# A change to a kernel

A Trainium2 kernel in raw Bass. Each change is traced through the code before it is run; then its result is given, and at the end why.

## The inputs

From the reference program:

~~~python
kernel_name = 'mk_gnn_preln_d2_gnn_r8_3482e6'
~~~

The reference program's inputs, by name, type and shape:

~~~text
x: float32 [6250, 512]
src: int32 [100000]
dst: int32 [100000]
edge_attr_4: float32 [100000, 4]
edge_attr_8: float32 [100000, 8]
L0_gnn_Wk: float32 [512, 256]
L0_gnn_bk: float32 [256]
L0_gnn_Wq: float32 [512, 256]
L0_gnn_bq: float32 [256]
L0_gnn_Wv: float32 [512, 256]
L0_gnn_bv: float32 [256]
L0_gnn_Wa: float32 [256, 512]
L0_gnn_ba: float32 [512]
L0_gnn_Wf: float32 [512, 512]
L0_gnn_bf: float32 [512]
L1_gnn_W_up0: float32 [128, 128]
L1_gnn_W_up1: float32 [128, 128]
L1_gnn_W_mlp1: float32 [8, 64]
L1_gnn_W_mlp2: float32 [64, 64]
L1_gnn_W_mlp3: float32 [64, 64]
L1_gnn_W_mlp4: float32 [64, 512]
L1_gnn_W_out0: float32 [256, 128]
L1_gnn_W_out1: float32 [256, 128]
~~~

## The kernel

This version passes the check below. Parts that the changes do not touch are left out, as marked.

~~~python
from contextlib import ExitStack
import concourse.bass as bass
from concourse import mybir
ALU = mybir.AluOpType
ACT = mybir.ActivationFunctionType
AX = mybir.AxisListType
F32 = mybir.dt.float32
F32R = mybir.dt.float32r
BF16 = mybir.dt.bfloat16
I32 = mybir.dt.int32
P = 128
D = 512
# ... lines 13 to 15 left out
MUL = 128
HID = 64
RB = 8
MW = 8 * MUL
U = 4
# ... lines 21 to 25 left out
SILU_2MOM = 1.679177
# ... lines 27 to 31 left out
def after(eng, sem, value):
    if not isinstance(value, int) or value > 0:
        eng.wait_ge(sem, value)
def held(eng, passed):
    eng.sem_inc(passed, 1)
def software_pipeline(eng, tiles, unroll, stages):
    rounds = tiles // unroll
    assert rounds > -(-max(lag for lag, _ in stages) // unroll)
    start = 1 + -(-max(lag for lag, _ in stages) // unroll)
    for t in range(start * unroll):
        for lag, stage in stages:
            if t >= lag:
                stage((t - lag) // unroll, (t - lag) % unroll)
    with eng.Fori(start, rounds) as i:
        for j in range(unroll):
            for lag, stage in stages:
                back = (j - lag) // unroll
                stage(i + back if back else i, (j - lag) % unroll)
    for t in range(rounds * unroll, tiles + max(lag for lag, _ in stages)):
        for lag, stage in stages:
            if t - lag < tiles:
                stage((t - lag) // unroll, (t - lag) % unroll)
def straight_pipeline(count, stages):
    for step in range(count + max(lag for lag, _ in stages)):
        for lag, stage in stages:
            if 0 <= step - lag < count:
                stage(step - lag)
# ... lines 59 to 64 left out
class Space:
    def __init__(self, nc, ctx, prefix):
        self.nc, self.ctx, self.prefix = nc, ctx, prefix
    def sb(self, name, shape, dt=F32):
        return self.ctx.enter_context(self.nc.sbuf_tensor(self.prefix + name, shape, dt))
    def ps(self, name, shape):
        return self.ctx.enter_context(self.nc.psum_tensor(self.prefix + name, shape, F32))
    def sem(self, name):
        return self.ctx.enter_context(self.nc.semaphore(self.prefix + name))
    def cleared_sem(self, name):
        return self.nc.alloc_semaphore(name=self.prefix + name)
def build_setup(nc, w, dram, n_rows, groups):
    half_groups = groups // 2
    with ExitStack() as ctx:
# ... lines 79 to 92 left out
        spans = s.sb("spans", [1, groups * U], I32)
# ... lines 94 to 105 left out
        def _(sync):
# ... lines 107 to 127 left out
            sync.dma_start(w["base"][:, :], dram["base"].to_broadcast([P, groups])).then_inc(base_in, 16)
            sync.dma_start(w["start"][:, :], dram["start"].to_broadcast([P, groups * U])).then_inc(base_in, 16)
# ... lines 130 to 132 left out
        def _(act):
# ... lines 134 to 138 left out
            for half in range(2):
                lo, hi = half * HID, (half + 1) * HID
                act.dma_start(mlp4[lo:hi, :], dram["L1_gnn_W_mlp4"]).then_inc(loaded, 16)
                act.dma_start(w["mlp1"][half * RB:(half + 1) * RB, lo:hi], dram["L1_gnn_W_mlp1"]).then_inc(loaded, 16)
                act.dma_start(w["mlp2"][lo:hi, lo:hi], dram["L1_gnn_W_mlp2"]).then_inc(loaded, 16)
                for copy in range(2):
                    act.dma_start(w["mlp3"][lo:hi, half, copy * HID:(copy + 1) * HID], dram["L1_gnn_W_mlp3"]).then_inc(loaded, 16)
            act.wait_ge(loaded, 16 * N_LOADED)
        @block.gpsimd
        def _(pool):
            pool.memset(w["mlp1"][:, :], 0.0).then_inc(cleared, 1)
            pool.memset(w["mlp2"][:, :], 0.0).then_inc(cleared, 1)
            pool.memset(w["mlp3"][:, :, :], 0.0).then_inc(cleared, 1)
# ... lines 152 to 162 left out
        def _(dve):
# ... lines 164 to 173 left out
            dve.tensor_tensor(from_base[:, :, :], least[:, :, :], group_base, ALU.subtract).then_inc(from_base_ready, 1)
            dve.wait_ge(from_base_ready, 1)
            dve.tensor_scalar(offset[:, :, :], from_base[:, :, :], float(P - SPAN), None, ALU.min).then_inc(offset_ready, 1)
# ... lines 177 to 180 left out
            dve.tensor_tensor(span_i[:, :, :], most[:, :, :], start[:, :, :], ALU.subtract).then_inc(span_ready, 1)
# ... lines 182 to 193 left out
            dve.tensor_tensor(w["wqkv_lo"][:, :, :], wqkv[:, :, :], w["wqkv_hi"][:, :, :].bitcast(F32), ALU.subtract)
            dve.tensor_tensor(w["mlp4_lo"][:, :], mlp4[:, :], w["mlp4_hi"][:, :].bitcast(F32), ALU.subtract)
            k = (SILU_2MOM / HID ** 0.5) / (2 * MUL) ** 0.5 / 10.0
            for c, factor in enumerate((k, k / 3.0 ** 0.5, k, k)):
                dve.tensor_scalar(w["wout"][:, c, :], wout[:, c, :], factor, None, ALU.mult)
def build_order(nc, w, dram, n_rows, n_edges):
    columns = n_edges // P
    groups = n_edges // (U * P)
    half_groups = groups // 2
    buckets = n_rows // BUCKET
    with ExitStack() as ctx:
# ... lines 205 to 226 left out
        spans = s.sb("spans", [1, groups], I32)
        widest = s.sb("widest", [1, 1])
        both = s.sb("both", [1, 1])
        ps_total = s.ps("ps_total", [P, buckets])
        ps_later = s.ps("ps_later", [P, buckets])
# ... lines 232 to 237 left out
        def _(sync):
# ... lines 239 to 246 left out
            sync.dma_start(w["src_base"][:, :], dram["src_base"].to_broadcast([P, groups])).then_inc(base_in, 16)
# ... lines 248 to 267 left out
        def _(dve):
# ... lines 269 to 274 left out
            for n in range(buckets):
                after(dve, counted, n - 1)
                dve.tensor_scalar(member[:, n % 2, :], bucket[:, :], float(n), None, ALU.is_equal, ALU.add,
# ... lines 278 to 283 left out
            dve.tensor_tensor(begin[:, :], upto[:, :], total[:, :], ALU.subtract).then_inc(begun, 1)
# ... lines 285 to 295 left out
            dve.tensor_tensor(span[:, :], of_edge[:, :, 1], of_edge[:, :, 0], ALU.subtract).then_inc(located, 1)
            dve.tensor_scalar(base[:, :], of_edge[:, :, 0], float(BUCKET), float(w["last_base"]), ALU.mult,
# ... lines 298 to 302 left out
            for n in range(buckets):
                after(dve, placed, n - 1)
                dve.tensor_scalar(member[:, n % 2, :], bucket[:, :], float(n), None, ALU.is_equal).then_inc(member_ready, 1)
# ... lines 306 to 314 left out
            dve.wait_ge(widest_ready, 1)
            dve.tensor_scalar(both[:, :], widest[:, :], float(SPAN // 2), w["widest"][:, 0:1], ALU.mult,
                              ALU.max).then_inc(widest_ready, 1)
            dve.wait_ge(widest_ready, 2)
            dve.tensor_scalar(w["wide"][:, :], both[:, :], float(SPAN), None, ALU.is_ge)
# ... lines 320 to 325 stand in the diff
        h = s.sb("h", [P, 2, D])
        hT_hi = s.sb("hT_hi", [P, 2, D], F32R)
        hT_lo = s.sb("hT_lo", [P, 2, D], F32R)
        q_out = s.sb("q_out", [P, 2, HD])
        kv_out = s.sb("kv_out", [P, 2, 2 * HD])
        stats = s.sb("stats", [P, 2, 6])
        mv = s.sb("mv", [P, 2, 2])
# ... lines 333 to 341 stand in the diff
        zeroed = s.sem("zeroed")
        (stats_ready, mv_ready, std_ready, rstd_ready, shift_ready, h_ready, xh_ready, turned, hi_ready, lo_ready,
         multiplied, q_ready, kv_ready) = (s.sem(n) for n in (
             "stats_ready", "mv_ready", "std_ready", "rstd_ready", "shift_ready", "h_ready", "xh_ready", "turned",
             "hi_ready", "lo_ready", "multiplied", "q_ready", "kv_ready"))
        dve_passed = s.sem("dve_passed")
        sorted_out = [s.sem(f"sorted_out{n}") for n in range(8)]
        block = ctx.enter_context(nc.Block())
        @block.sync
        def _(sync):
            def load(i, n):
                t, j = 4 * i + n, n % 2
                after(sync, xh_ready, t - 3)
# ... lines 355 to 359 left out
                sync.dma_start(dram["msg_rows_t"][t, :, :], w["zeros"][:, :]).then_inc(zeroed, 16)
            def store(i, n):
                t, j = 4 * i + n, n % 2
                after(sync, q_ready, t + 1)
                sync.dma_start(dram["q_tab_t"][t, :, :], q_out[:, j, :]).then_inc(out_q[j], 16)
# ... lines 365 to 370 stand in the diff
                sync.wait_ge(out_kv[j], 16 * tiles // 2)
        @block.vector
        def _(dve):
            def moments(i, n):
                t, j = 4 * i + n, n % 2
# ... lines 376 to 390 left out
            def subtract_high(i, n):
                t, j = 4 * i + n, n % 2
                dve.wait_ge(hi_ready, t + 1)
                after(dve, multiplied, t - 1)
                dve.tensor_tensor(hT_lo[:, j, :], ps_t[j][:, :], hT_hi[:, j, :].bitcast(F32),
                                  ALU.subtract).then_inc(lo_ready, 1)
            def add_bias(i, n):
                t, j = 4 * i + n, n % 2
                dve.wait_ge(multiplied, t + 1)
                after(dve, out_q[j], 16 * (2 * i + n // 2))
                dve.tensor_tensor(q_out[:, j, :], ps_q[j][:, :], w["bqkv"][:, 0:HD], ALU.add).then_inc(q_ready, 1)
                after(dve, out_kv[j], 16 * (2 * i + n // 2))
                dve.tensor_tensor(kv_out[:, j, :], ps_kv[j][:, :], w["bqkv"][:, HD:3 * HD],
                                  ALU.add).then_inc(kv_ready, 1)
            def add_residual(i, n):
                t, j = 4 * i + n, n % 2
# ... lines 407 to 412 stand in the diff
                t, j = 4 * i + n, n % 2
                act.wait_ge(mv_ready, t + 1)
                after(act, rstd_ready, t - 1)
                act.activation(std[:, j, :], mv[:, j, 1:2], ACT.Sqrt, bias=w["eps"][:, :]).then_inc(std_ready, 1)
            def normalise(i, n):
# ... lines 418 to 420 left out
                after(act, xh_ready, t - 1)
                act.activation(h[:, j, :], x[:, n, :], ACT.Relu, bias=shift[:, j, :],
                               scale=rstd[:, j, :]).then_inc(h_ready, 1)
            def copy_turned(i, n):
                t, j = 4 * i + n, n % 2
                act.wait_ge(turned, t + 1)
# ... lines 427 to 432 stand in the diff
                after(pool, sorted_out[t % 8], 16 * (t // 8))
                pool.indirect_dma_start(dram["record"], bass.IndirectOffsetOnAxis(ap=w["spot"][:, t:t + 1], axis=0),
                                        w["record"][:, t, :], None).then_inc(sorted_out[t % 8], 16)
            for n in range(8):
                pool.wait_ge(sorted_out[n], 16 * (columns // 8))
        @block.tensor
        def _(pe):
            def turn(i, n):
                t, j = 4 * i + n, n % 2
                pe.wait_ge(h_ready, t + 1)
                after(pe, lo_ready, t - 1)
                for c in range(D // P):
                    last = pe.transpose(ps_t[j][:, c * P:(c + 1) * P], h[:, j, c * P:(c + 1) * P], w["ident"][:, :])
                last.then_inc(turned, 1)
            def multiply(i, n):
                t, j = 4 * i + n, n % 2
                pe.wait_ge(lo_ready, t + 1)
                after(pe, q_ready, t - 1)
                after(pe, kv_ready, t - 1)
                for out, lo, hi in ((ps_q[j], 0, HD), (ps_kv[j], HD, 3 * HD)):
                    for c in range(D // P):
                        high, low = (part[:, j, c * P:(c + 1) * P] for part in (hT_hi, hT_lo))
                        w_high, w_low = (w[part][:, c, lo:hi] for part in ("wqkv_hi", "wqkv_lo"))
                        pe.matmul(out[:, :], high, w_high, start=(c == 0), stop=False)
                        pe.matmul(out[:, :], high, w_low, start=False, stop=False)
# ... lines 458 to 463 stand in the diff
    G2 = 2 * U
    with ExitStack() as ctx:
        s = Space(nc, ctx, "at_")
        recv = s.sb("recv", [P, 2, U], I32)
        send = s.sb("send", [P, 2, U], I32)
# ... lines 469 to 476 left out
        earlier = s.sb("earlier", [P, U, P])
# ... lines 478 to 488 left out
        ps_q = s.ps("ps_q", [P, 2, U, HD])
        ps_b = s.ps("ps_b", [P, U, D])
# ... lines 491 to 493 left out
        gathered = [s.sem(f"gathered{n}") for n in range(3)]
        record_in = [s.sem(f"record_in{n}") for n in range(4)]
        idx_in = record_in[0:2]
        window_in = [s.sem(f"window_in{n}") for n in range(3)]
        scattered = [s.sem(f"scattered{r}") for r in range(NREP)]
        (place_ready, same_ready, turned, near_t_ready, spread, prod_ready, score_ready, earlier_ready, rank_ready,
         first_ready, row_f_ready, row_ready, exp_ready, msg_ready, summed, sums_ready, passed) = (s.sem(n) for n in (
             "place_ready", "same_ready", "turned", "near_t_ready", "spread", "prod_ready", "score_ready",
             "earlier_ready", "rank_ready", "first_ready", "row_f_ready", "row_ready", "exp_ready",
             "msg_ready", "summed", "sums_ready", "passed"))
        block = ctx.enter_context(nc.Block())
        def scatters_done(eng, i, slot):
# ... lines 506 to 508 left out
            eng.wait_ge(scattered[r], 16 * ((G2 // NREP) * i + slot // NREP + 1))
        def sync_program(sync, windowed):
# ... lines 511 to 535 left out
            if windowed:
                straight_pipeline(groups, [(0, load_records), (1, load_window)])
            else:
                software_pipeline(sync, tiles, G2, [(0, load)])
        def pool_program(pool, windowed):
# ... lines 541 to 551 left out
            def scatter(i, slot):
                b, u = slot // U, slot % U
                r = slot % NREP
                k = G2 * i + slot
                pool.wait_ge(sums_ready, k + 1)
                after(pool, scattered[r], 16 * ((G2 // NREP) * i + slot // NREP))
# ... lines 558 to 573 left out
            if windowed:
                straight_pipeline(groups, [(0, gather_sorted), (2, add_window)])
                pool.wait_ge(scattered[0], 16 * groups)
            else:
                software_pipeline(pool, tiles, G2, [(0, gather), (10, scatter)])
                for r in range(NREP):
                    pool.wait_ge(scattered[r], 16 * tiles // NREP)
        def vector_program(dve, windowed):
            def attend(i, slot):
# ... lines 583 to 587 left out
                after(dve, summed, U * (g - 1))
# ... lines 589 to 591 left out
                dve.tensor_scalar(off[:, :], recv[:, b, :], w["spare_f"][:, 0:1], None, ALU.subtract).then_inc(place_ready, 1)
# ... lines 593 to 614 left out
                for u in range(U):
                    last = dve.tensor_tensor(
# ... lines 617 to 619 left out
                last.then_inc(msg_ready, 1)
            def find_near(g):
                dve.wait_ge(record_in[g % 4], 16 * (g // 4 + 1))
                after(dve, same_ready, g)
                dve.tensor_scalar(place[:, :], record[:, g % 4, :, 0], w["src_base"][:, g:g + 1], None,
                                  ALU.subtract).then_inc(place_ready, 1)
                dve.wait_ge(place_ready, g + 1)
                after(dve, summed, g - 2)
# ... lines 628 to 639 left out
            def weigh_values(g):
                b = g % 2
                dve.wait_ge(exp_ready, g + 1)
                after(dve, summed, g - 1)
# ... lines 644 to 646 left out
            if windowed:
                straight_pipeline(groups, [(1, score_edges), (0, find_near), (1, weigh_values)])
            else:
                software_pipeline(dve, tiles, G2, [(U, attend)])
        def scalar_program(act, windowed):
            def exponentials(i, slot):
# ... lines 653 to 657 left out
                after(act, summed, U * (g - 1))
                act.activation(m[:, b, :, HD:AW], score[:, b, :].rearrange("p (u h) -> p u h", h=H),
                               ACT.Exp, scale=float(DK) ** -0.5).then_inc(exp_ready, 1)
            def copy_sums(i, slot):
                b, u = slot // U, slot % U
                k = G2 * i + slot
                act.wait_ge(summed, k + 1)
# ... lines 665 to 670 left out
            def window_exponentials(g):
                act.wait_ge(score_ready, g + 1)
                after(act, summed, g - 1)
                act.activation(m[:, g % 2, :, HD:AW], score[:, g % 2, :].rearrange("p (u h) -> p u h", h=H),
                               ACT.Exp, scale=float(DK) ** -0.5).then_inc(exp_ready, 1)
            def copy_window(g):
                act.wait_ge(summed, g + 1)
                after(act, scattered[0], 16 * (g - 1))
                act.copy(sums[:, g % 2, 0, :], ps_window[g % 2]).then_inc(sums_ready, 1)
            if windowed:
                straight_pipeline(groups, [(1, window_exponentials), (2, copy_window), (0, copy_turned)])
            else:
                software_pipeline(act, tiles, G2, [(U, exponentials), (G2, copy_sums)])
        def tensor_program(pe, windowed):
            def add_up(i, slot):
                b, u = slot // U, slot % U
                g = 2 * i + b
                k = G2 * i + slot
# ... lines 689 to 692 left out
                pe.matmul(ps_sum[u], same[:, b, u, :], m[:, b, u, :], start=True, stop=True).then_inc(summed, 1)
            def turn_near(g):
                pe.wait_ge(same_ready, g + 1)
                after(pe, near_t_ready, g - 1)
                for u in range(U):
                    last = pe.transpose(ps_turned[g % 2][:, u * P:(u + 1) * P], near[:, g % 3, u, :], w["ident"][:, :])
                last.then_inc(turned, 1)
# ... lines 700 to 706 left out
            def add_window(g):
                pe.wait_ge(msg_ready, g + 1)
                after(pe, sums_ready, g - 1)
                for u in range(U):
                    last = pe.matmul(ps_window[g % 2], near[:, g % 3, u, :], m[:, g % 2, u, :],
                                     start=(u == 0), stop=(u == U - 1))
                last.then_inc(summed, 1)
            if windowed:
                straight_pipeline(groups, [(2, add_window), (1, spread_queries), (0, turn_near)])
            else:
                software_pipeline(pe, tiles, G2, [(G2, add_up)])
# ... lines 718 to 732 left out
def build_update(nc, w, dram, n_rows):
    tiles = n_rows // P
    with ExitStack() as ctx:
# ... lines 736 to 757 left out
        ps_a = s.ps("ps_a", [P, HD])
        ps_1 = [s.ps(f"ps_1{j}", [P, 4 * P]) for j in range(2)]
        ps_2 = [s.ps(f"ps_2{j}", [P, D]) for j in range(2)]
        ps_h = s.ps("ps_h", [P, D])
        ps_s = [s.ps(f"ps_s{j}", [P, D]) for j in range(2)]
        part_in = [s.sem(f"part_in{j}") for j in range(2)]
        out_s = [s.sem(f"out_s{j}") for j in range(2)]
        names = ("tot_ready", "empty_ready", "den_ready", "rden_ready", "a_ready", "a_turned", "aT_ready", "multiplied1",
                 "r1T_ready", "hi_ready", "lo_ready", "wf_split", "multiplied2", "dense_ready", "x2_ready", "stats_ready", "mv_ready", "std_ready",
                 "rstd_ready", "shift_ready", "h_ready", "h_turned", "hT_ready", "multiplied3", "s_ready")
        (tot_ready, empty_ready, den_ready, rden_ready, a_ready, a_turned, aT_ready, multiplied1, r1T_ready,
         hi_ready, lo_ready, wf_split, multiplied2, dense_ready, x2_ready, stats_ready, mv_ready, std_ready, rstd_ready, shift_ready, h_ready,
         h_turned, hT_ready, multiplied3, s_ready) = (s.sem(n) for n in names)
        dve_passed = s.sem("dve_passed")
        block = ctx.enter_context(nc.Block())
        @block.sync
        def _(sync):
# ... lines 775 to 783 left out
            software_pipeline(sync, tiles, 2, [(0, load), (12, store)])
# ... lines 785 to 787 left out
        def _(dve):
            dve.tensor_copy(wf_hi[:, :, :], w["wf"][:, :, :]).then_inc(wf_split, 1)
            dve.wait_ge(wf_split, 1)
            dve.tensor_tensor(wf_lo[:, :, :], w["wf"][:, :, :], wf_hi[:, :, :].bitcast(F32), ALU.subtract).then_inc(wf_split, 1)
            def subtract_high(i, j):
# ... lines 793 to 795 left out
                dve.tensor_tensor(r1T_lo[:, j, :, :], r1T[:, j, :, :], r1T_hi[:, j, :, :].bitcast(F32),
                                  ALU.subtract).then_inc(lo_ready, 1)
# ... lines 798 to 836 left out
            def copy_turned(i, j):
# ... lines 838 to 840 left out
                dve.tensor_copy(hT[:, j, :], ps_h[:, :]).then_inc(hT_ready, 1)
            software_pipeline(dve, tiles, 2, [(9, copy_turned), (6, scales), (0, normalise_sums), (3, subtract_high), (5, add_residual)])
        @block.scalar
        def _(act):
# ... lines 845 to 849 left out
            def relu1(i, j):
                t = 2 * i + j
                act.wait_ge(multiplied1, t + 1)
                after(act, lo_ready, t - 1)
# ... lines 854 to 866 left out
            def normalise(i, j):
# ... lines 868 to 870 left out
                act.activation(h[:, j, 0, :], w["xh"][:, t, 0:MUL], ACT.Relu, bias=shift[:, j, :],
                               scale=rstd[:, j, :]).then_inc(h_ready, 1)
                act.activation(h[:, j, 1:4, :], w["xh"][:, t, MUL:D].rearrange("p (u m) -> p m u", m=3), ACT.Relu,
                               bias=shift[:, j, :], scale=rstd[:, j, :]).then_inc(h_ready, 1)
            def copy_s(i, j):
# ... lines 876 to 878 left out
                act.mul(s_out[:, j, :], ps_s[j][:, :], float(MUL) ** -0.5).then_inc(s_ready, 1)
            software_pipeline(act, tiles, 2, [(6, deviation), (1, copy_aT), (3, round_r1T), (2, relu1), (11, copy_s), (7, normalise)])
        @block.tensor
        def _(pe):
            pe.wait_ge(wf_split, 2)
            def turn_a(i, j):
# ... lines 885 to 887 left out
                for c in range(2):
                    last = pe.transpose(ps_a[:, c * P:(c + 1) * P], a[:, j, c * P:(c + 1) * P], w["ident"][:, :])
                last.then_inc(a_turned, 1)
            def layer1(i, j):
                t = 2 * i + j
                pe.wait_ge(aT_ready, t + 1)
                after(pe, r1T_ready, 4 * (t - 1))
                for o in range(4):
                    for c in range(2):
                        last = pe.matmul(ps_1[j][:, o * P:(o + 1) * P], w["wa"][:, c, o * P:(o + 1) * P], aT[:, j, c, :],
                                         start=(c == 0), stop=(c == 1))
                last.then_inc(multiplied1, 1)
            def layer2(i, j):
                t = 2 * i + j
                pe.wait_ge(lo_ready, t + 1)
                after(pe, dense_ready, t - 1)
                for c in range(4):
                    pe.matmul(ps_2[j][:, :], r1T_hi[:, j, c, :], wf_hi[:, c, :], start=(c == 0), stop=False)
                    pe.matmul(ps_2[j][:, :], r1T_hi[:, j, c, :], wf_lo[:, c, :], start=False, stop=False)
                    last = pe.matmul(ps_2[j][:, :], r1T_lo[:, j, c, :], wf_hi[:, c, :], start=False, stop=(c == 3))
                last.then_inc(multiplied2, 1)
            def turn_h(i, j):
# ... lines 910 to 912 left out
                for c in range(4):
                    last = pe.transpose(ps_h[:, c * P:(c + 1) * P], h[:, j, c, :], w["ident"][:, :])
                last.then_inc(h_turned, 1)
            def up(i, j):
# ... lines 917 to 919 left out
                for c in range(4):
                    last = pe.matmul(ps_s[j][:, c * P:(c + 1) * P], hT[:, j, c * P:(c + 1) * P],
                                     w["wup"][:, min(c, 1), :], start=True, stop=True)
                last.then_inc(multiplied3, 1)
            software_pipeline(pe, tiles, 2, [(1, turn_a), (2, layer1), (4, layer2), (10, up), (8, turn_h)])
def build_messages(nc, w, dram, n_edges):
    tiles = n_edges // P
    G2 = 2 * U
    with ExitStack() as ctx:
        s = Space(nc, ctx, "ms_")
        send = s.sb("send", [P, 2, U], I32)
# ... lines 931 to 941 stand in the diff
        place = s.sb("place", [P, 2, U])
        near = s.sb("near", [P, 2, U, PAD + SPAN])
        near_y = s.sb("near_y", [P, 2, U, 4 * (PAD + SPAN) + PAD])
        earlier = s.sb("earlier", [P, U, P])
        rank = s.sb("rank", [P, U])
        first = s.sb("first", [P, U])
        off = s.sb("off", [P, U])
        row_f = s.sb("row_f", [P, U])
        row = [s.sb(f"row{n}", [P, 1], I32) for n in range(G2)]
        dot1 = s.sb("dot1", [P, 2, MUL])
        dot2 = s.sb("dot2", [P, MUL])
# ... lines 953 to 971 stand in the diff
            return near_y[:, b, :, PAD:].rearrange("p u (m c) -> p u m c", m=4)[:, :, :, 0:SPAN]
        def sync_program(sync, windowed):
            def load(i, slot):
                if slot % U:
# ... lines 976 to 984 stand in the diff
                    after(sync, row_f_ready, g - 1)
                held(sync, passed)
                after(sync, to_y_ready, g - 1)
                held(sync, passed)
# ... lines 989 to 998 left out
            software_pipeline(sync, tiles, G2, [(0, load)])
        def indices_in(eng, i, b, windowed):
            eng.wait_ge(idx_in[b], (48 if windowed else 64) * (i + 1))
        def pool_program(pool, windowed):
            def gather(i, slot):
                b, u = slot // U, slot % U
                k = G2 * i + slot
                if u == 0:
                    indices_in(pool, i, b, windowed)
                after(pool, prods_ready, k - G2 + 1)
# ... lines 1009 to 1011 left out
            def add_to_rows(i, slot):
                k = G2 * i + slot
# ... lines 1014 to 1029 left out
            if windowed:
                software_pipeline(pool, tiles, G2, [(0, gather), (G2, add_to_window)])
                pool.wait_ge(scattered, 16 * tiles // U)
            else:
                software_pipeline(pool, tiles, G2, [(0, gather), (7, add_to_rows)])
                pool.wait_ge(scattered, 16 * tiles)
        def vector_program(dve, windowed):
            def receivers(i, slot):
# ... lines 1038 to 1042 left out
                dve.tensor_tensor(place[:, b, :], recv[:, b, :], w["start"][:, bass.ds(g * U, U)],
                                  ALU.subtract).then_inc(place_ready, 1)
                dve.wait_ge(place_ready, g + 1)
                after(dve, summed, U * (g - 1))
# ... lines 1047 to 1051 left out
            def shared_receivers(i, slot):
# ... lines 1053 to 1057 left out
                after(dve, summed, U * (g - 1))
# ... lines 1059 to 1068 left out
                dve.tensor_scalar(off[:, :], recv[:, b, :], w["spare_f"][:, 0:1], None, ALU.subtract).then_inc(off_ready, 1)
                dve.wait_ge(rank_ready, g + 1)
                dve.tensor_scalar(first[:, :], rank[:, :], 0.0, None, ALU.is_equal).then_inc(first_ready, 1)
                dve.wait_ge(first_ready, g + 1)
                dve.wait_ge(off_ready, g + 1)
                dve.tensor_tensor(row_f[:, :], first[:, :], off[:, :], ALU.mult).then_inc(row_f_ready, 1)
                dve.wait_ge(row_f_ready, g + 1)
                for u in range(U):
# ... lines 1077 to 1090 stand in the diff
                dve.wait_ge(gathered[slot], 16 * (i + 1))
                dve.wait_ge(dot1_ready, k + 1)
                after(dve, dot_ready, k)
                dve.scalar_tensor_tensor(out=dot2[:, :], in0=node[:, slot, 2, :], scalar=y[:, b, u, 2:3], in1=dot1[:, j, :],
                                         op0=ALU.mult, op1=ALU.add).then_inc(dot2_ready, 1)
# ... lines 1096 to 1099 left out
            def products(i, slot):
                j = slot % 2
                k = G2 * i + slot
                dve.wait_ge(weighed, k + 1)
                after(dve, summed, k - 1)
# ... lines 1105 to 1108 left out
                                  node[:, slot, 1:4, :], ALU.mult)
                dve.wait_ge(dot_ready, k + 1)
                dve.tensor_tensor(prods[:, j, 5, :], wts[:, 3, :], dot[:, j, :], ALU.mult).then_inc(prods_ready, 1)
            if windowed:
                dve.memset(near[:, :, :, :].rearrange("p b u c -> p (b u c)"), 0.0).then_inc(padded, 1)
# ... lines 1114 to 1140 stand in the diff
                if u == 0:
                    indices_in(act, i, b, windowed)
                act.wait_ge(gathered[slot], 16 * (i + 1))
                after(act, dot2_ready, k - 1)
                act.activation(dot1[:, j, :], node[:, slot, 1, :], ACT.Copy, scale=y[:, b, u, 1:2]).then_inc(dot1_ready, 1)
            def copy_group(i, slot):
# ... lines 1147 to 1150 left out
                act.wait_ge(summed, U * (g + 1))
                after(act, scattered, 16 * (g - 1))
                for half in range(2):
                    act.copy(sums[:, b, :].rearrange("p (n k) -> p k n", k=8)[:, half * 4:(half + 1) * 4, :],
                             ps_m[b][:, half * D:(half + 1) * D].rearrange("p (k n) -> p k n", k=4)).then_inc(sums_ready, 1)
            def copy_tile(i, slot):
                k = G2 * i + slot
                act.wait_ge(summed, k + 1)
                after(act, scattered, 16 * (k - 1))
                for half in range(2):
# ... lines 1161 to 1196 stand in the diff
            def add_up(i, slot):
                b, u, j = slot // U, slot % U, slot % 2
                g = 2 * i + b
                k = G2 * i + slot
                if u == 0:
# ... lines 1202 to 1209 left out
                pe.matmul(ps_m[j][:, 7 * MUL:8 * MUL], to[:, b, u, :], prods[:, j, 5, :],
                          start=True, stop=True).then_inc(summed, 1)
            def add_up_window(i, slot):
                b, u, j = slot // U, slot % U, slot % 2
                g = 2 * i + b
                k = G2 * i + slot
                if u == 0:
                    after(pe, sums_ready, 2 * (g - 1))
                    for half in range(2):
                        pe.matmul(ps_m[b][:, half * D:(half + 1) * D], w["zero"][:, 0:P], w["zero"][:, :],
# ... lines 1220 to 1226 left out
                for block_of_row in range(3):
                    add(block_of_row * P, block_of_row, near_y[:, b, u, PAD:2 * PAD + SPAN])
                add(3 * P - PAD, 3, near_y[:, b, u, 0:PAD + SPAN])
                pe.matmul(ps_m[b][:, 4 * P:7 * P].rearrange("p (k n) -> p k n", k=3)[:, :, bass.ds(offset, SPAN)],
                          prods[:, j, 4, :], planes(b)[:, u, 1:4, :], start=False, stop=(u == U - 1),
# ... lines 1232 to 1238 stand in the diff
        @block.gpsimd
        def _(pool):
            by_path(pool, w["wide"], pool_program)
        @block.vector
        def _(dve):
# ... lines 1244 to 1250 left out
def build_output(nc, w, dram, n_rows):
    tiles = n_rows // P
    TERMS = [((0, 0), (7, 1)), ((4, 2), (1, 3)), ((5, 2), (2, 3)), ((6, 2), (3, 3))]
    with ExitStack() as ctx:
# ... lines 1255 to 1258 left out
        ps_t = [s.ps(f"ps_t{n}", [P, D]) for n in range(4)]
        ps_o = [s.ps(f"ps_o{n}", [P, D]) for n in range(4)]
        tot_in = [s.sem(f"tot_in{n}") for n in range(4)]
        stored = [s.sem(f"stored{j}") for j in range(2)]
        turned, totT_ready, multiplied, out_ready = (s.sem(n) for n in (
            "turned", "totT_ready", "multiplied", "out_ready"))
        block = ctx.enter_context(nc.Block())
        def sync_program(sync, windowed):
            def load(i, n):
                t = 4 * i + n
                if windowed:
                    after(sync, multiplied, t - 3)
# ... lines 1271 to 1278 left out
            software_pipeline(sync, tiles, 4, [(0, load), (4, store)])
            for j in range(2):
                sync.wait_ge(stored[j], 16 * tiles // 2)
        def vector_program(dve, windowed):
            def add_residual(i, n):
                t = 4 * i + n
                dve.wait_ge(multiplied, t + 1)
# ... lines 1286 to 1291 left out
            software_pipeline(dve, tiles, 4, [(0, add_residual)])
        def scalar_program(act, windowed):
            def copy_turned(i, n):
                t = 4 * i + n
                for half in range(2):
                    act.wait_ge(turned, 2 * t + half + 1)
                    after(act, multiplied, t - 1)
                    act.copy(totT[:, n % 2, half * D:(half + 1) * D], ps_t[2 * (n % 2) + half][:, :]).then_inc(totT_ready, 1)
            if not windowed:
                software_pipeline(act, tiles, 4, [(0, copy_turned)])
        def tensor_program(pe, windowed):
            def turn(i, n):
# ... lines 1304 to 1306 left out
                for half in range(2):
                    for c in range(4):
                        last = pe.transpose(ps_t[2 * (n % 2) + half][:, c * P:(c + 1) * P],
                                            tot[:, n, half * D + c * P:half * D + (c + 1) * P], w["ident"][:, :])
                    last.then_inc(turned, 1)
            def multiply(i, n):
# ... lines 1313 to 1320 left out
                for o, terms in enumerate(TERMS):
                    for a, (block_of_row, weight) in enumerate(terms):
                        last = pe.matmul(ps_o[n][:, o * MUL:(o + 1) * MUL], by_block[:, block_of_row, :],
                                         w["wout"][:, weight, :], start=(a == 0), stop=(a == 1))
                last.then_inc(multiplied, 1)
            software_pipeline(pe, tiles, 4, [(0, multiply)] if windowed else [(0, turn), (1, multiply)])
# ... lines 1327 to 1338 left out
def build(nc, dram, n_rows, n_edges):
    groups = n_edges // (U * P)
    def scratch(name, shape, dt=F32):
        return nc.dram_tensor(name, shape, dt, kind="Internal").ap()
    dram["q_tab"] = scratch("q_tab", (n_rows, HD))
    dram["kv_tab"] = scratch("kv_tab", (n_rows, 2 * HD))
    dram["s_tab"] = scratch("s_tab", (n_rows, D))
    dram["att_sum"] = [scratch(f"att_sum{r}", (n_rows, AW)) for r in range(NREP)]
    msg_sum = scratch("msg_sum", (n_rows * MW,))
    dram["msg_rows"] = msg_sum.rearrange("(n k) -> n k", k=MW)
    dram["msg_cols"] = msg_sum.rearrange("(c k) -> c k", c=P)
    dram["base"] = scratch("base", (1, groups), I32)
# ... lines 1351 to 1356 stand in the diff
    dram["span"] = scratch("span", (1, groups * U), I32)
    by_tile = "(t p) n -> t p n"
    for name in ("q_tab", "kv_tab", "s_tab", "msg_rows", "out"):
        dram[name + "_t"] = dram[name].rearrange(by_tile, p=P)
    dram["att_sum_t"] = [table.rearrange(by_tile, p=P) for table in dram["att_sum"]]
    with ExitStack() as ctx:
        s = Space(nc, ctx, "w_")
        w = {
            "xh": s.sb("xh", [P, n_rows // P, D]),
            "mlp1": s.sb("mlp1", [2 * RB, P]),
            "mlp2": s.sb("mlp2", [P, P]),
            "mlp3": s.sb("mlp3", [P, 2, P]),
# ... lines 1369 to 1372 left out
            "before": s.sb("before", [P, P]),
            "iota_f": s.sb("iota_f", [P, P]),
            "spare_f": s.sb("spare_f", [P, 1]),
            "base": s.sb("base", [P, groups], I32),
            "start": s.sb("start", [P, groups * U]),
            "offset": s.sb("offset", [1, groups * U], I32),
            "zero": s.sb("zero", [P, 4 * MUL], BF16),
            "src_base": s.sb("src_base", [P, groups], I32),
# ... lines 1381 to 1384 left out
        with ExitStack() as first_layer:
# ... lines 1386 to 1394 left out
            with ExitStack() as projection:
                s = Space(nc, projection, "w_")
                w |= {
# ... lines 1398 to 1401 left out
                    "record": s.sb("record", [P, n_edges // P, 2], I32),
                    "spot": s.sb("spot", [P, n_edges // P], I32),
                }
                with nc.cleanup_on_exit():
                    build_setup(nc, w, dram, n_rows, groups)
                    build_order(nc, w, dram, n_rows, n_edges)
                build_project(nc, w, dram, n_rows, n_edges)
            build_attention(nc, w, dram, n_edges)
            build_update(nc, w, dram, n_rows)
        build_messages(nc, w, dram, n_edges)
# ... lines 1412 to 1415 left out
def layout(inputs):
# ... lines 1417 to 1420 left out
    n_rows, n_edges = node_rows(n), edge_rows(e)
    groups = n_edges // (U * P)
# ... lines 1423 to 1426 left out
    for name, a in (("src", src), ("dst", dst)):
        full = np.full(n_edges, n, a.dtype)
        full[:e] = a
        arrays[name + "_row"] = full.reshape(groups, 1, U * P)
        arrays[name + "_col"] = np.ascontiguousarray(full.reshape(groups, U, P).transpose(0, 2, 1))
    y = np.asarray(inputs["edge_attr_4"])
    full = np.zeros((n_edges, 4), y.dtype)
    full[:e] = y
    arrays["y"] = np.ascontiguousarray(full.reshape(groups, U, P, 4).transpose(0, 2, 1, 3)).reshape(groups, P, U * 4)
    radial = np.asarray(inputs["edge_attr_8"])
    full = np.zeros((n_edges, RB), radial.dtype)
    full[:e] = radial
    arrays["radial"] = np.ascontiguousarray(
        full.reshape(groups, 2, 2 * P, RB).transpose(0, 1, 3, 2)).reshape(groups, 2 * RB, 2 * P)
    return arrays, n_rows, n_edges
def kernel(**inputs):
# ... lines 1443 to 1445 left out
    arrays, n_rows, n_edges = layout(inputs)
    nc = bacc.Bacc("TRN2", target_bir_lowering=False, num_devices=1)
    dram, by_name = {}, {}
    for name, a in arrays.items():
        by_name[f"in_{name}"] = a
        dram[name] = nc.dram_tensor(f"in_{name}", a.shape, mybir.dt.from_np(a.dtype), kind="ExternalInput").ap()
    dram["out"] = nc.dram_tensor("out", (n_rows, D), F32, kind="ExternalOutput").ap()
    build(nc, dram, n_rows, n_edges)
    result = run_bass_kernel_spmd(nc, [by_name], core_ids=[0])
    return result.results[0]["out"][:np.asarray(inputs["x"]).shape[0]]
~~~

## The check

Each version is built for the chip and then run in the instruction-level simulator with its race detector on. The run must end, and the outputs must be finite and agree with the reference within bounds. A version can fail by a data race, a semaphore race, a deadlock, NaN or inf, wrong values, a read of memory that it has not written, or a refusal by the build. The simulator fills memory that was never written with NaN and refuses most reads of bytes that still belong to an earlier tile.

## Change 1, to the kernel above

~~~diff
--- before.py
+++ after.py
@@ -320,6 +320,7 @@
 def build_project(nc, w, dram, n_rows, n_edges):
     tiles = n_rows // P
     columns = n_edges // P
+    groups = n_edges // (U * P)
     with ExitStack() as ctx:
         s = Space(nc, ctx, "pj_")
         x = s.sb("x", [P, 4, D])
@@ -333,9 +334,20 @@
         std = s.sb("std", [P, 2, 1])
         rstd = s.sb("rstd", [P, 2, 1])
         shift = s.sb("shift", [P, 2, 1])
+        radial = s.sb("radial", [2 * RB, 4, 2 * P])
+        h3 = x[:, 0:2, :]
+        h1 = x[:, 2, :].rearrange("p (b e) -> p b e", b=2)
+        h2 = x[:, 3, :].rearrange("p (b e) -> p b e", b=2)
+        parts = [hT_hi[:, 0, :], hT_hi[:, 1, :], hT_lo[:, 0, :], hT_lo[:, 1, :]]
         ps_t = [s.ps(f"ps_t{j}", [P, D]) for j in range(2)]
         ps_q = [s.ps(f"ps_q{j}", [P, HD]) for j in range(2)]
         ps_kv = [s.ps(f"ps_kv{j}", [P, 2 * HD]) for j in range(2)]
+        ps_hidden = [ps_t[n][:, 0:2 * P] for n in range(2)]
+        ps_last = ps_kv
+        radial_in = [s.sem(f"radial_in{n}") for n in range(4)]
+        parts_out = [s.sem(f"parts_out{n}") for n in range(4)]
+        (hidden1, hidden2, hidden3, h1_ready, h2_ready, h3_ready, parts_ready) = (s.sem(n) for n in (
+            "hidden1", "hidden2", "hidden3", "h1_ready", "h2_ready", "h3_ready", "parts_ready"))
         x_in = [s.sem(f"x_in{n}") for n in range(4)]
         out_q = [s.sem(f"out_q{j}") for j in range(2)]
         out_kv = [s.sem(f"out_kv{j}") for j in range(2)]
@@ -365,6 +377,17 @@
                 after(sync, kv_ready, t + 1)
                 sync.dma_start(dram["kv_tab_t"][t, :, :], kv_out[:, j, :]).then_inc(out_kv[j], 16)
             software_pipeline(sync, tiles, 4, [(0, load), (0, clear), (7, store)])
+            def load_radial(g):
+                n = g % 4
+                after(sync, hidden1, g - 3)
+                sync.dma_start(radial[:, n, :], dram["radial"][g, :, :]).then_inc(radial_in[n], 16)
+            def store_parts(g):
+                n = g % 4
+                sync.wait_ge(parts_ready, g + 1)
+                sync.dma_start(dram["parts"][g, :, :], parts[n].bitcast(F32)).then_inc(parts_out[n], 16)
+            straight_pipeline(groups, [(0, load_radial), (3, store_parts)])
+            for n in range(4):
+                sync.wait_ge(parts_out[n], 16 * len(range(n, groups, 4)))
             sync.wait_ge(zeroed, 16 * (NREP + 1) * tiles)
             for j in range(2):
                 sync.wait_ge(out_q[j], 16 * tiles // 2)
@@ -407,6 +430,11 @@
                 dve.wait_ge(h_ready, t + 1)
                 dve.tensor_tensor(w["xh"][:, t, :], x[:, n, :], h[:, j, :], ALU.add).then_inc(xh_ready, 1)
             software_pipeline(dve, tiles, 4, [(1, scales), (3, add_residual), (4, subtract_high), (6, add_bias), (0, moments)])
+            def split_h3(g):
+                dve.wait_ge(h3_ready, g + 1)
+                dve.tensor_tensor(parts[g % 4][HID:P, :], h3[HID:P, g % 2, :], parts[g % 4][HID:P, :].bitcast(F32),
+                                  ALU.subtract).then_inc(parts_ready, 1)
+            straight_pipeline(groups, [(0, split_h3)])
         @block.scalar
         def _(act):
             def deviation(i, n):
@@ -427,6 +455,26 @@
                 after(act, multiplied, t - 1)
                 act.copy(hT_hi[:, j, :], ps_t[j][:, :]).then_inc(hi_ready, 1)
             software_pipeline(act, tiles, 4, [(1, deviation), (4, copy_turned), (2, normalise)])
+            def silu1(g):
+                act.wait_ge(hidden1, g + 1)
+                after(act, hidden2, g - 1)
+                act.activation(h1[:, g % 2, :], ps_hidden[0], ACT.Silu, scale=float(RB) ** -0.5).then_inc(h1_ready, 1)
+            def silu2(g):
+                act.wait_ge(hidden2, g + 1)
+                after(act, hidden3, g - 1)
+                act.activation(h2[:, g % 2, :], ps_hidden[1], ACT.Silu,
+                               scale=SILU_2MOM * float(HID) ** -0.5).then_inc(h2_ready, 1)
+            def silu3(g):
+                act.wait_ge(hidden3, g + 1)
+                if g >= 4:
+                    act.wait_ge(parts_out[g % 4], 16 * (g // 4))
+                act.activation(parts[g % 4], ps_last[g % 2][:, :], ACT.Silu, scale=SILU_2MOM * float(HID) ** -0.5)
+                after(act, parts_ready, g - 1)
+                act.activation(h3[HID:P, g % 2, :], ps_last[g % 2][HID:P, :], ACT.Silu,
+                               scale=SILU_2MOM * float(HID) ** -0.5).then_inc(h3_ready, 1)
+            act.wait_ge(xh_ready, tiles)
+            act.wait_ge(multiplied, tiles)
+            straight_pipeline(groups, [(2, silu3), (1, silu2), (0, silu1)])
         @block.gpsimd
         def _(pool):
             for t in range(columns):
@@ -458,6 +506,24 @@
                         last = pe.matmul(out[:, :], low, w_high, start=False, stop=(c == D // P - 1))
                 last.then_inc(multiplied, 1)
             software_pipeline(pe, tiles, 4, [(5, multiply), (3, turn)])
+            def layer1(g):
+                pe.wait_ge(radial_in[g % 4], 16 * (g // 4 + 1))
+                after(pe, h1_ready, g)
+                pe.matmul(ps_hidden[0], w["mlp1"][:, :], radial[:, g % 4, :], start=True, stop=True).then_inc(hidden1, 1)
+            def layer2(g):
+                pe.wait_ge(h1_ready, g + 1)
+                after(pe, h2_ready, g)
+                pe.matmul(ps_hidden[1], w["mlp2"][:, :], h1[:, g % 2, :], start=True, stop=True).then_inc(hidden2, 1)
+            def layer3(g):
+                pe.wait_ge(h2_ready, g + 1)
+                after(pe, h3_ready, g - 1)
+                for half in range(2):
+                    last = pe.matmul(ps_last[g % 2][:, half * 2 * P:(half + 1) * 2 * P], w["mlp3"][:, half, :], h2[:, g % 2, :],
+                                     start=True, stop=True)
+                last.then_inc(hidden3, 1)
+            pe.wait_ge(lo_ready, tiles)
+            pe.wait_ge(kv_ready, tiles)
+            straight_pipeline(groups, [(2, layer3), (1, layer2), (0, layer1)])
 def build_attention(nc, w, dram, n_edges):
     tiles = n_edges // P
     groups = tiles // U
@@ -931,11 +997,7 @@
         recv = s.sb("recv", [P, 2, U], I32)
         recv_row = s.sb("recv_row", [P, 2, U, P], I32)
         y = s.sb("y", [P, 2, U, 4])
-        radial = s.sb("radial", [2 * RB, 2, 2 * P])
-        h1 = s.sb("h1", [P, 2 * P])
-        h2 = s.sb("h2", [P, 2 * P])
-        h3 = s.sb("h3", [P, 2, U * P])
-        h3_parts = s.sb("h3_parts", [P, 2, U * P], F32R)
+        h3_parts = s.sb("h3_parts", [P, 2, U * P])
         node = s.sb("node", [P, G2, 4, MUL])
         to = s.sb("to", [P, 2, U, P])
         to_y = s.sb("to_y", [P, 2, U, 4, P])
@@ -953,19 +1015,18 @@
         dot = s.sb("dot", [P, 2, MUL])
         prods = s.sb("prods", [P, 2, 6, MUL])
         sums = s.sb("sums", [P, 2, MW])
-        ps_h = [s.ps(f"ps_h{n}", [P, U * P]) for n in range(2)]
         ps_w = [s.ps(f"ps_w{n}", [P, 4 * MUL]) for n in range(2)]
         ps_m = [s.ps(f"ps_m{n}", [P, MW]) for n in range(2)]
         idx_in = [s.sem(f"idx_in{b}") for b in range(2)]
-        mlp_in = [s.sem(f"mlp_in{b}") for b in range(2)]
+        parts_in = [s.sem(f"parts_in{b}") for b in range(2)]
         gathered = [s.sem(f"gathered{n}") for n in range(G2)]
         names = ("scattered", "place_ready", "to_ready", "earlier_ready", "rank_ready", "first_ready", "off_ready",
                  "row_f_ready", "row_ready", "to_y_ready", "dot1_ready", "dot2_ready", "dot_ready", "prods_ready",
-                 "hidden", "h1_ready", "h2_ready", "h3_ready", "parts_ready", "weighed", "summed",
+                 "weighed", "summed",
                  "sums_ready", "passed", "padded")
         (scattered, place_ready, to_ready, earlier_ready, rank_ready, first_ready, off_ready,
          row_f_ready, row_ready, to_y_ready, dot1_ready, dot2_ready, dot_ready, prods_ready,
-         hidden, h1_ready, h2_ready, h3_ready, parts_ready, weighed, summed,
+         weighed, summed,
          sums_ready, passed, padded) = (s.sem(n) for n in names)
         block = ctx.enter_context(nc.Block())
         def planes(b):
@@ -976,9 +1037,9 @@
                     return
                 b = slot // U
                 g = 2 * i + b
-                after(sync, hidden, 4 * (g - 1))
+                after(sync, weighed, U * (g - 1))
                 held(sync, passed)
-                sync.dma_start(radial[:, b, :], dram["radial"][g, :, :]).then_inc(mlp_in[b], 16)
+                sync.dma_start(h3_parts[:, b, :], dram["parts"][g, :, :]).then_inc(parts_in[b], 16)
                 if windowed:
                     after(sync, place_ready, g - 1)
                 else:
@@ -1077,14 +1138,6 @@
                     after(dve, scattered, 16 * (U * (g - 2) + u + 1))
                     dve.tensor_scalar(row[U * b + u][:, :], row_f[:, u:u + 1], w["spare_f"][:, 0:1], None,
                                       ALU.add).then_inc(row_ready, 1)
-            def split_h3(i, slot):
-                if slot % U:
-                    return
-                b = slot // U
-                g = 2 * i + b
-                dve.wait_ge(h3_ready, g + 1)
-                dve.tensor_tensor(h3_parts[HID:P, b, :], h3[HID:P, b, :], h3_parts[HID:P, b, :].bitcast(F32),
-                                  ALU.subtract).then_inc(parts_ready, 1)
             def dots(i, slot):
                 b, u, j = slot // U, slot % U, slot % 2
                 k = G2 * i + slot
@@ -1114,27 +1167,8 @@
                 dve.memset(near_y[:, :, :, :].rearrange("p b u c -> p (b u c)"), 0.0).then_inc(padded, 1)
                 dve.wait_ge(padded, 2)
             receivers_stage = receivers if windowed else shared_receivers
-            software_pipeline(dve, tiles, G2, [(3, receivers_stage), (4, split_h3), (5, dots), (6, products)])
+            software_pipeline(dve, tiles, G2, [(3, receivers_stage), (5, dots), (6, products)])
         def scalar_program(act, windowed):
-            def silu(i, slot):
-                layer, b = (0, 1, None, 2)[slot % U], slot // U
-                g = 2 * i + b
-                if layer is None:
-                    return
-                n = 3 * b + layer
-                act.wait_ge(hidden, 4 * g + (layer + 1 if layer < 2 else 4))
-                if layer == 0:
-                    act.activation(h1[:, :], ps_h[n % 2][:, 0:2 * P], ACT.Silu, scale=float(RB) ** -0.5).then_inc(h1_ready, 1)
-                elif layer == 1:
-                    act.activation(h2[:, :], ps_h[n % 2][:, 0:2 * P], ACT.Silu,
-                                   scale=SILU_2MOM * float(HID) ** -0.5).then_inc(h2_ready, 1)
-                else:
-                    after(act, weighed, U * (g - 1))
-                    act.activation(h3_parts[:, b, :], ps_h[n % 2][:, :], ACT.Silu,
-                                   scale=SILU_2MOM * float(HID) ** -0.5)
-                    after(act, parts_ready, g - 1)
-                    act.activation(h3[HID:P, b, :], ps_h[n % 2][HID:P, :], ACT.Silu,
-                                   scale=SILU_2MOM * float(HID) ** -0.5).then_inc(h3_ready, 1)
             def first_dot(i, slot):
                 b, u, j = slot // U, slot % U, slot % 2
                 k = G2 * i + slot
@@ -1161,36 +1195,18 @@
                     act.copy(sums[:, slot % 2, half * D:(half + 1) * D],
                              ps_m[slot % 2][:, half * D:(half + 1) * D]).then_inc(sums_ready, 1)
             if windowed:
-                software_pipeline(act, tiles, G2, [(0, silu), (4, first_dot), (7, copy_group)])
+                software_pipeline(act, tiles, G2, [(4, first_dot), (7, copy_group)])
             else:
-                software_pipeline(act, tiles, G2, [(0, silu), (4, first_dot), (7, copy_tile)])
+                software_pipeline(act, tiles, G2, [(4, first_dot), (7, copy_tile)])
         def tensor_program(pe, windowed):
-            def mlp(i, slot):
-                layer, b = (0, 1, 2, 2)[slot % U], slot // U
-                half = slot % U - 2
-                g = 2 * i + b
-                n = 3 * b + layer
-                if layer == 0:
-                    pe.wait_ge(mlp_in[b], 16 * (i + 1))
-                    after(pe, h2_ready, g)
-                    pe.matmul(ps_h[n % 2][:, 0:2 * P], w["mlp1"][:, :], radial[:, b, :],
-                              start=True, stop=True).then_inc(hidden, 1)
-                elif layer == 1:
-                    pe.wait_ge(h1_ready, g + 1)
-                    after(pe, h3_ready, g)
-                    pe.matmul(ps_h[n % 2][:, 0:2 * P], w["mlp2"][:, :], h1[:, :], start=True, stop=True).then_inc(hidden, 1)
-                else:
-                    pe.wait_ge(h2_ready, g + 1)
-                    pe.matmul(ps_h[n % 2][:, half * 2 * P:(half + 1) * 2 * P], w["mlp3"][:, half, :], h2[:, :],
-                              start=True, stop=True).then_inc(hidden, 1)
             def weigh(i, slot):
                 b, u = slot // U, slot % U
                 g = 2 * i + b
                 k = G2 * i + slot
                 if u == 0:
-                    pe.wait_ge(parts_ready, g + 1)
+                    pe.wait_ge(parts_in[b], 16 * (i + 1))
                 after(pe, prods_ready, k - 1)
-                parts = h3_parts[:, b, u * P:(u + 1) * P]
+                parts = h3_parts[:, b, u * P:(u + 1) * P].bitcast(F32R)
                 pe.matmul(ps_w[slot % 2][:, :], parts, w["mlp4_hi"][:, :], start=True, stop=False)
                 pe.matmul(ps_w[slot % 2][:, :], parts, w["mlp4_lo"][:, :],
                           start=False, stop=True).then_inc(weighed, 1)
@@ -1232,7 +1248,7 @@
                           skip_group_check=True)
                 add(7 * P - PAD, 5, near[:, b, u, :]).then_inc(summed, 1)
             add_up_stage = add_up_window if windowed else add_up
-            software_pipeline(pe, tiles, G2, [(0, mlp), (6, weigh), (7, add_up_stage)])
+            software_pipeline(pe, tiles, G2, [(6, weigh), (7, add_up_stage)])
         @block.sync
         def _(sync):
             by_path(sync, w["wide"], sync_program)
@@ -1351,6 +1367,7 @@
     dram["src_base"] = scratch("src_base", (1, groups), I32)
     dram["src_span"] = scratch("src_span", (1, groups), I32)
     dram["record"] = scratch("record", (n_edges, 2), I32)
+    dram["parts"] = scratch("parts", (groups, P, U * P))
     dram["record_g"] = dram["record"].rearrange("(g p u) k -> g p (u k)", p=P, u=U)
     dram["offset"] = scratch("offset", (1, groups * U), I32)
     dram["start"] = scratch("start", (1, groups * U))
~~~

### Trace

1. Hunks in order.
   - `build_project` gains `groups = n_edges // (U * P)`.
   - It gains a `radial` tile of [16, 4, 256] F32. `h3`, `h1`, `h2` become views of `x`, and `parts` four views of `hT_hi`/`hT_lo` (F32R).
   - `ps_hidden` views the first 1 KiB of each `ps_t`, and `ps_last` is `ps_kv`. There are 15 new semaphores.
   - Sync gains `load_radial`/`store_parts` and final waits. DVE gains `split_h3`. ACT gains `silu1..3` after two waits. PE gains `layer1..3` after two waits.
   - `build_messages` loses its radial, h1, h2, h3, `ps_h` and MLP semaphores. `h3_parts` becomes F32, loaded by DMA on `parts_in[b]`.
   - Its load wait becomes `after(sync, weighed, U * (g - 1))`. `split_h3`, `silu` and `mlp` leave the stage lists. `weigh` waits for `parts_in` and bitcasts to F32R.
   - `dram["parts"]` is (groups, 128, 512) F32.

2. Reuse of `x`. Could a group's `h1` write land on rows still being read? ACT first runs `act.wait_ge(xh_ready, tiles)`. `add_residual` reads `x[:, n, :]` and posts `xh_ready`, after `h_ready`. ACT's own `normalise` read feeds that `h_ready`, and the moments feed it through shift and rstd. All x loads precede their own `xh_ready`. Every old access is therefore finished before `silu1(0)`.

3. Reuse of `hT_hi`/`hT_lo`. Readers are PE `multiply` (both) and DVE `subtract_high` (`hT_hi`). `act.wait_ge(multiplied, tiles)` covers the PE. `multiply` itself waited for `lo_ready` at t+1, so the DVE read and write are behind it too. `silu3(0)` may write `parts[0]`.

4. Reuse of PSUM. `layer1(0)` writes the bank of `ps_t[0]`, last read by ACT `copy_turned` and DVE `subtract_high`. `pe.wait_ge(lo_ready, tiles)` covers the DVE read, and the DVE had waited on `hi_ready`, which covers ACT's. `layer3` writes `ps_kv`, read by `add_bias`, and `pe.wait_ge(kv_ready, tiles)` covers that. The two `ps_t` tiles are 2 KiB each, so the two hidden layers sit in different banks.

5. Slots in steady state, traced at g = 0, 1, 5 and the last.
   - `layer1(5)` waits for `h1_ready` ≥ 5, so `silu1(4)` has read `ps_hidden[0]`. `layer2(5)` waits for `h2_ready` ≥ 5, likewise.
   - `layer3(5)` waits for `h3_ready` ≥ 4, so `silu3(3)` has read `ps_last[1]`. The first activation of `silu3` posts nothing, but ScalarE's queue is strict FIFO (the Trainium skill, page on PSUM), and the increment is on the second, later activation. Is that also enough for the reader `split_h3`, an engine away, since issue order alone is not completion? Both activations stream through one pipeline at one element per cycle: 512 columns on 128 partitions, then 512 columns on 64. The second finishes behind the first. The removed `silu` had this pair too, but the closing fact is the ordered ACT pipeline.
   - `silu1(5)` writes `h1[:, 1]` after `hidden2` ≥ 4, so `layer2(3)` is done. `silu2(5)` needs `hidden3` ≥ 4, so `layer3(3)` is done.
   - `silu3(5)` writes `parts[1]` after `parts_out[1]` ≥ 16, the store of group 1. It writes `h3[:, 1]` after `parts_ready` ≥ 4, so `split_h3(3)` is done.
   - `load_radial(5)` needs `hidden1` ≥ 2, so `layer1(1)` has read slot 1.
   - At g = 0 and 1 the `after` thresholds are not positive or already met. The last group uses the same formulas, with no loads beyond it.

6. Semaphores with several DMAs. `radial_in[n]` for g+4 is issued only after `layer1(g)`, which had waited for its own 16. `parts_out[n]` for g+4 follows `silu3(g+4)`, which waited for store g. One DMA is in flight per semaphore, so no mixed counts. The final waits `16 * len(range(n, groups, 4))` equal the number of stores per slot.

7. Deadlock in the new section? At step s PE runs layer3(s-2), layer2(s-1), layer1(s), and ACT runs silu3(s-2), silu2(s-1), silu1(s). layer3(s-2) needs silu2(s-2) from ACT step s-1, which needs layer2(s-2) from PE step s-1. layer2(s-1) needs silu1(s-1), fed by layer1(s-1). Sync at step s runs load(s), then store(s-3). That store needs silu3(s-3) at ACT step s-1, which needs radial only up to s-2 and the store of s-7. Each arrow points backwards, so no cycle forms.

8. Operands. `split_h3` has both SBUF inputs at partition 64, the same quadrant, with exact in-place overlap. The two start=True matmuls in one `ps_last` bank use columns 0:256 and 256:512 and accumulate nothing, so clearing bits harms neither. `mlp1..3` are written in setup, and ACT waits for `loaded`. Stationary widths are 128 and moving widths 256. Scales match the removed code: RB^-0.5, then SILU_2MOM·HID^-0.5 twice. `store_parts` bitcasts to F32, so the HWDGE copy does not cast.

9. Messages data. `weigh` reads `h3_parts[:, b, ...]` after `parts_in[b]` ≥ 16(i+1). The overwrite for group g waits for `weighed` ≥ 4(g-1), meaning groups through g-2. At g = 2 that is 4, group 0. One load per b is in flight. Values were already rounded when ACT and DVE wrote F32R views, so reading the same bits as F32R loses nothing. Would the builder object to F32R read from a DMA-written F32 tile? The Trainium skill does not say, and no printed line refuses it. Both stationary and moving operands are F32R.

10. Messages deadlock, since `weighed` is later than the old `hidden`. Indices of group g now wait for weigh(4g-5), which needs products(4g-7). Before blocking on group g, DVE (lag 3) has run products through 4g-4. ACT (lag 4) has run copies through 4g-4. Pool (lag 0) has run `add_to_rows` through 4g-8. products(4g-7) needs add_up(4g-9), which needs copy_tile(4g-11), whose scatter requirement is through 4g-13. All precede the blocks. In the windowed path, pool has run `add_to_window` through slot 4g-9, whose last complete group is g-3. The copy of group g-3 needs scatters only through g-5. This closes too.

11. Removed waits: `hidden`, `mlp_in`, `h1/h2/h3_ready`, `parts_ready`, and `weighed` on ACT. They guarded only removed buffers, except the `hidden` wait before the index loads. Its replacement implies that group g-2 is fully weighed, at least as late. The index and y loads at 989 to 998 are left out, but they gain order and lose none.

12. Space. PSUM in project stays the same, and messages drop two banks. SBUF grows by 4 KiB in project and shrinks in messages. The project total cannot be formed from the printed lines. DRAM: the stores are awaited on sync before the block ends, and `build_messages` is a later block.

13. Forecast. No printed fault is found. The riskiest new access is `silu3` writing `parts` over `hT_hi`/`hT_lo`, closed by `act.wait_ge(multiplied, tiles)` and the `parts_out` wait. Residual risk is a builder objection to the F32R bitcast, or project space. The version should pass.

Verdict before the run: it passes the check (chance of passing: 81 in 100).

### Result

The version passed the check. It also gave the right result on a Trainium2 chip.

## Why change 1 passed

A near version failed with a data race:

~~~text
PsumBankConflict: PSUM bank conflict (core 0): Activation READ(pj_ps_t0) and the earlier PE WRITE(pj_ps_t0) both use PSUM bank 0, partitions 0-31, and nothing orders them: the earlier instruction is PE instruction #1405 and engine Activation is only synchronized with PE instructions through #1404.
Prior Instruction I-9061 :  PE Matmult wait:S[pj_h1_ready]>=1 out=[dt.float32@pj_ps_t0_set:[[512, 128], [1, 256]]] in=[dt.float32@pj_radial_set+256:[[1024, 16], [1, 256]], dt.float32@w_mlp1_set:[[128, 16], [1, 128]]] start_tensor_calc=True stop_tensor_calc=True tile_size=(32, 128) tile_position=(0, 0)  update:S[pj_hidden1]++1
[cut]
~~~

From that version to this one:

~~~diff
--- before.py
+++ after.py
@@ -343,5 +343,5 @@
         ps_q = [s.ps(f"ps_q{j}", [P, HD]) for j in range(2)]
         ps_kv = [s.ps(f"ps_kv{j}", [P, 2 * HD]) for j in range(2)]
-        ps_hidden = [ps_t[0][:, n * 2 * P:(n + 1) * 2 * P] for n in range(2)]
+        ps_hidden = [ps_t[n][:, 0:2 * P] for n in range(2)]
         ps_last = ps_kv
         radial_in = [s.sem(f"radial_in{n}") for n in range(4)]
~~~

The place most likely to break is PSUM in the new MLP section, where PE writes one hidden layer while ACT reads the other. In step 1 PE issues `layer2(0)` and then `layer1(1)`. The latter waits only for `radial_in` and `h1_ready` ≥ 1. ACT starts `silu2(0)` once `hidden2` ≥ 1, so `layer1(1)` and `silu2(0)` are unordered by design. `ps_hidden = [ps_t[n][:, 0:2 * P] for n in range(2)]` puts the layers in two banks. Within each bank `after(pe, h1_ready, g)` and `after(pe, h2_ready, g)` order the rewrite behind the read.

The near version cut both layers out of `ps_t[0]` at disjoint columns. Its message names PE #1405, a matmul on `pj_radial_set+256` waiting for `pj_h1_ready` ≥ 1, which is `layer1(1)`. ACT was synchronized only through #1404, so the reader is likely `silu2(0)` behind `layer2(0)`; the ACT instruction is cut.

The deciding rule comes from the Trainium skill's PSUM page and agrees with the message: two engines on one bank and one 32-partition quadrant at once collide, disjoint columns included. In the passing version PE writes bank `ps_t[0]` while ACT reads `ps_t[1]`. The near version was not run on a chip.

The trace in hindsight. The forecast was right. Step 4 decided it with "the two hidden layers sit in different banks", and step 5 with the `h1_ready` and `h2_ready` waits inside each bank. The trace did not name the unordered pair `layer1(g+1)` and `silu2(g)` that makes the two banks necessary. One statement is false, without effect on the forecast: step 11 says that the removed waits, except `hidden`, guarded only removed buffers. The removed `after(act, weighed, U * (g - 1))` and `pe.wait_ge(parts_ready, g + 1)` guarded `h3_parts`, which stays; sync's `weighed` wait and `parts_in` now guard it, as step 9 traced. The `hidden` wait guarded the removed `radial`. The result settles step 9's doubt about the `bitcast(F32R)` of a DMA-written tile and step 12's project space. Step 10 rested partly on left-out lines for the `copy_tile` dependency of `add_up`.

To carry over. When pipelined stages get PSUM views, list each PE write and ACT read that no semaphore orders, and check that they fall in different banks; disjoint columns of one bank on the same partitions do not separate them.
